# A change to a kernel

A Trainium2 kernel in raw Bass. Each change is traced through the code before it is run; then its result is given, and at the end why.

## The inputs

The reference program's inputs, by name, type and shape:

~~~text
x: float32 [16, 512, 128]
adj: int32 [16, 512, 512]
L0_gnn_W: float32 [128, 128]
L0_gnn_a_1: float32 [128, 1]
L0_gnn_a_2: float32 [128, 1]
L0_gnn_a_12: float32 [128, 128]
L0_gnn_W_1: float32 [128, 128]
L0_gnn_W_2: float32 [128, 128]
L0_ffn_gate_w: float32 [128, 16]
L0_ffn_gate_b: float32 [16]
L0_ffn_w1: float32 [16, 128, 256]
L0_ffn_b1: float32 [16, 256]
L0_ffn_w2: float32 [16, 256, 128]
L0_ffn_b2: float32 [16, 128]
L0_ffn_gamma: float32 [128]
L0_ffn_beta: float32 [128]
~~~

## The kernel

This version passes the check below. Parts that the changes do not touch are left out, as marked.

~~~python
from contextlib import ExitStack
import concourse.bass as bass
from concourse import mybir
F32 = mybir.dt.float32
BF16 = mybir.dt.bfloat16
I32 = mybir.dt.int32
U32 = mybir.dt.uint32
ALU = mybir.AluOpType
ACT = mybir.ActivationFunctionType
AX_X = mybir.AxisListType.X
P = 128
ALPHA = 0.2
# ... lines 13 to 15 left out
def graph_attention_and_routed_experts(nc, x, adj, W, a_1, a_2, a_12, W_1, W_2, gate_w, gate_b, w1, b1, w2, b2,
                                       gamma, beta, out):
    G, N, D = x.shape
    TPG = N // P
    TILES = G * TPG
    TOK = G * N
    E, _, F = w1.shape
    FC = F // P
    K = 2
    assert D == P and N == 512 and FC == 2 and E == 16
    META = 2
    ROW = D + META
    BIN = TOK + P
    PAD_ROW = E * BIN
# ... lines 30 to 34 left out
    bins = nc.dram_tensor("expert_bins", (PAD_ROW + P, ROW), F32, kind="Internal").ap()
    results = nc.dram_tensor("expert_results", (TOK * K, D), F32, kind="Internal").ap()
    with ExitStack() as ctx:
        def sb(name, shape, dt=F32):
            return ctx.enter_context(nc.sbuf_tensor(name, shape, dt))
        def sem(name):
            return ctx.enter_context(nc.semaphore(name))
        bank = [ctx.enter_context(nc.psum_tensor(f"bank{i}", [P, 512], F32)) for i in range(8)]
        ident = sb("ident", [P, P])
        ident_bf = sb("ident_bf", [P, P], BF16)
        ones_bf = sb("ones_bf", [P, P], BF16)
        before_bf = sb("before_bf", [P, P], BF16)
# ... lines 47 to 58 left out
        M_sb = sb("M_sb", [P, D])
        u1 = sb("u1", [P, 1])
        u2 = sb("u2", [P, 1])
        W21 = sb("W21", [P, 2 * D])
        gate_sb = sb("gate_sb", [P, E])
# ... lines 64 to 71 left out
        x_sb = sb("x_sb", [P, TILES, D])
        xn_all = sb("xn_all", [P, TILES, D])
        token2 = sb("token2", [P, TILES])
        ay4 = sb("ay4", [P, TILES])
        row_min = sb("row_min", [P, TPG])
        row_sum = sb("row_sum", [P, TILES])
        gap = sb("gap", [P, TILES])
        with ExitStack() as graph_only:
            adj_sb = graph_only.enter_context(nc.sbuf_tensor("adj_sb", [P, TPG, N], I32))
            no_edge = graph_only.enter_context(nc.sbuf_tensor("no_edge", [P, TPG, N], BF16))
            prob = graph_only.enter_context(nc.sbuf_tensor("prob", [P, TPG, N], F32))
        yy = sb("yy", [P, 2, TPG, K * D])
        acc = sb("acc", [P, 2, TPG, D])
# ... lines 85 to 93 stand in the diff
        zneg = sb("zneg", [P, TPG, D])
        rinv = sb("rinv", [P, TPG])
        bn = sb("bn", [P, 2 * TPG, 6])
        mv = sb("mv", [P, 2 * TPG, 2])
# ... lines 98 to 105 stand in the diff
        top_no = sb("top_no", [P, TPG, 8], U32)
        chosen = sb("chosen", [P, TPG, K])
        onehot = sb("onehot", [P, TPG * K, E])
        member = sb("member", [P, TPG, E], BF16)
        base = sb("base", [P, E])
        place = sb("place", [P, TPG, E])
        picked = sb("picked", [P, TPG * K, E])
# ... lines 113 to 134 left out
        s_early, s_gnn_w, s_late, s_const = sem("early_loaded"), sem("gnn_weights_loaded"), sem("late_loaded"), sem("constants_made")
        s_wt, s_wt_sb = sem("setup_matmul_done"), sem("setup_copied")
        s_x, s_adj = sem("x_loaded"), sem("adj_loaded")
        s_mask = sem("mask_made")
        s_bn, s_bn1, s_bn2 = sem("first_stats_made"), sem("feat_stats_made"), sem("row_stats_made")
        s_mv1, s_mv2 = sem("feat_variances_made"), sem("row_variances_made")
        s_rs1, s_rs2 = sem("feat_rstd_made"), sem("row_rstd_made")
        s_row_out, s_row_kept, s_slots = sem("row_out_copied"), sem("row_kept"), sem("slot_steps")
        s_pow = [sem("feat_rstd_step"), sem("row_rstd_step")]
        s_feat, s_x2n = sem("feat_made"), sem("rows_made")
        s_ft, s_ft_sb = sem("featT_done"), sem("featT_copied")
        s_qt, s_qt_sb = sem("qT_done"), sem("qT_copied")
        s_small, s_ay, s_logit = sem("ay_done"), sem("ay_copied"), sem("logits_done")
        s_hv, s_hv_sb = sem("vh_done"), sem("vh_copied")
        s_s, s_relu, s_em, s_exp = sem("scores_done"), sem("relu_made"), sem("masked_logits_made"), sem("prob_made")
        s_pt, s_pta, s_ptd = sem("probT_done"), sem("probT_even_copied"), sem("probT_odd_copied")
        s_pv, s_z, s_zneg, s_e = sem("pv_done"), sem("z_made"), sem("zneg_made"), sem("elu_exp_made")
        s_zs = sem("z_steps")
        s_x2t, s_x2t_sb = sem("x2T_done"), sem("x2T_copied")
        s_gate = sem("gate_steps")
        s_member, s_rank, s_slot = sem("member_made"), sem("rank_done"), sem("slots_made")
        s_bin = sem("rows_in_bins")
        s_tab, s_tab_done, s_pad = sem("table_steps"), sem("table_made"), sem("padding_written")
        s_padrow = sem("pad_tile_written")
        s_xg = [sem(f"tokens_loaded_{u}") for u in range(TU)]
        s_tx, s_xgt = sem("xgT_done"), sem("xgT_copied")
        s_wc, s_mm1, s_hr = sem("w1_copied"), sem("hidden_done"), sem("hidden_relu_made")
        s_mm2, s_y = sem("expert_out_done"), sem("expert_out_made")
        s_sc = [sem(f"results_scattered_{u}") for u in range(TU)]
        s_gap, s_w = sem("gate_exp_made"), sem("weight_steps")
        s_yy = [sem(f"results_loaded_{u}") for u in range(2)]
        s_fin, s_fmv, s_frs, s_fn, s_fo = sem("final_steps"), sem("final_var"), sem("final_rstd"), sem("final_scaled"), sem("final_made")
        s_out = [sem(f"out_stored_{u}") for u in range(2)]
        s_settled = {name: sem(f"waited_{name}") for name in ("Pool", "DVE")}
        def wait_for(eng, s, value):
            if not isinstance(value, int) or value > 0:
                eng.wait_ge(s, value)
        def settle(eng):
            eng.sem_inc(s_settled[eng.engine.name], 1)
        def tiles_of(array, k):
            return array[:, k * TPG:(k + 1) * TPG] if isinstance(k, int) else array[:, bass.ds(k * TPG, TPG)]
        def tile_at(array, k, i):
            t = k * TPG + i
            return array[:, bass.ds(t, 1)] if not isinstance(t, int) else array[:, t:t + 1]
        class Steps:
            def __init__(self, eng, s, turn, each):
                self.eng, self.s, self.turn, self.each, self.n = eng, s, turn, each, 0
            def did(self, ins):
                ins.then_inc(self.s, 1)
                self.n += 1
            def wait(self):
                self.eng.wait_ge(self.s, self.turn * self.each + self.n)
# ... lines 187 to 198 stand in the diff
        def int_registers(eng, table, at, n, high):
            named[0] += 1
            regs = [eng.alloc_register(f"{table.name}_{named[0]}_{i}") for i in range(n)]
            eng.reg_load(regs, table[0:1, bass.ds(at, n)] if not isinstance(at, int) else table[0:1, at:at + n])
            out = [nc.s_assert_within(eng.snap(r), 0, high, skip_runtime_bounds_check_because="made from counts")
                   for r in regs]
            return out, regs
        def free_registers(eng, regs):
            for r in regs:
# ... lines 208 to 215 stand in the diff
            x_v = x.rearrange("g (i p) d -> g p i d", p=P)
# ... lines 217 to 234 stand in the diff
            sp.wait_ge(s_tab, 1)
            for e0 in range(0, E, 8):
                at, regs = int_registers(sp, base_i, e0, 8, PAD_ROW)
                for e in range(8):
                    sp.dma_start(bins[bass.ds(at[e], P), :], pad_rows[:, :]).then_inc(s_pad, 16)
                free_registers(sp, regs)
            sp.wait_ge(s_pad, 16 * E)
            sp.wait_ge(s_tab_done, 1)
            sp.wait_ge(s_bin, 16 * K * TILES)
            def loads(k):
                at, regs = int_registers(sp, first_row_i, k * TU, TU, PAD_ROW)
                for u in range(TU):
                    t = k * TU + u
                    wait_for(sp, s_tx, t - TU + 1)
                    wait_for(sp, s_y, t - TU + 1)
                    sp.dma_start(xg[:, u, :], bins[bass.ds(at[u], P), :]).then_inc(s_xg[u], 16)
                free_registers(sp, regs)
            loads(0)
            with sp.Fori(1, TURNS) as k:
                loads(k)
            for u in range(TU):
                sp.wait_ge(s_sc[u], 16 * TURNS)
            res_v = results.rearrange("(g i p k) d -> g p i (k d)", g=G, p=P, k=K)
            out_v = out.rearrange("g (i p) d -> g p i d", p=P)
            def load_results(h, b):
                g = h * 2 + b
                wait_for(sp, s_fn, g - 1)
                src = res_v[g] if isinstance(g, int) else res_v[bass.ds(g, 1)].rearrange("a p i d -> p (a i) d")
                sp.dma_start(yy[:, b, :, :], src).then_inc(s_yy[b], 16)
            def store(h, b):
                g = h * 2 + b
                wait_for(sp, s_fo, g + 1)
                dst = out_v[g] if isinstance(g, int) else out_v[bass.ds(g, 1)].rearrange("a p i d -> p (a i) d")
                sp.dma_start(dst, outn[:, b, :, :]).then_inc(s_out[b], 16)
# ... lines 269 to 276 left out
            for b in range(2):
                sp.wait_ge(s_out[b], 16 * (G // 2))
        @block.gpsimd
        def _(pool):
# ... lines 281 to 301 left out
            nc.gpsimd.iota(token2[:, :], [[K * P, TILES]], base=0, channel_multiplier=K,
                           allow_small_or_imprecise_dtypes=True).then_inc(s_const, 1)
            def rstds(o, n, made, done):
                pool.wait_ge(made, n)
                settle(pool)
                nc.gpsimd.tensor_scalar(var_eps[:, o:o + TPG], mv[:, o:o + TPG, 1:2].rearrange("p a b -> p (a b)"), EPS,
                                        None, ALU.add).then_inc(s_pow[o // TPG], 1)
# ... lines 309 to 330 stand in the diff
                    pool.wait_ge(s_y, k * TU + u + 1)
                    settle(pool)
                    nc.gpsimd.indirect_dma_start(results, bass.IndirectOffsetOnAxis(ap=dest[:, u:u + 1], axis=0),
                                                 y[:, u, :], None, bounds_check=TOK * K - 1,
                                                 oob_is_err=False).then_inc(s_sc[u], 16)
            with pool.Fori(0, TURNS) as k:
                scatter_results(k)
            def final_rstd(g):
                pool.wait_ge(s_fmv, g + 1)
                settle(pool)
                nc.gpsimd.tensor_scalar(var_eps[:, 0:TPG], mv[:, 0:TPG, 1:2].rearrange("p a b -> p (a b)"), EPS, None,
                                        ALU.add).then_inc(s_pow[0], 1)
                pool.wait_ge(s_pow[0], g + G + 1)
                nc.gpsimd.tensor_tensor(rstd[:, 0:TPG], var_eps[:, 0:TPG], half[:, 0:TPG], ALU.pow).then_inc(s_frs, 1)
# ... lines 345 to 347 left out
        def _(act):
            def bcast(v, n):
                return v.rearrange("(a n) -> a n", a=1).to_broadcast((P, n))
            for dst, src in ((W_sb[:, :], W), (a12_sb[:, :], a_12), (a1_sb[:, :], a_1), (a2_sb[:, :], a_2),
                             (W21[:, 0:D], W_2), (W21[:, D:2 * D], W_1), (gate_sb[:, :], gate_w),
                             (b1_rows[:, :], b1.rearrange("e (c p) -> (e c) p", p=P)),
                             (gate_bias[:, :], bcast(gate_b, E))):
                act.dma_start(dst, src).then_inc(s_gnn_w, 16)
            act.dma_start(w1_sb[:, :].rearrange("p (e f) -> p e f", e=E), w1.rearrange("e p f -> p e f")).then_inc(s_late, 16)
            act.dma_start(w2_sb[:, :].rearrange("p (a d) -> p a d", d=D),
                          w2.rearrange("e (c p) d -> p (e c) d", p=P)).then_inc(s_late, 16)
            act.dma_start(b2_all[:, :], bcast(b2.rearrange("e d -> (e d)"), E * D)).then_inc(s_late, 16)
# ... lines 360 to 367 stand in the diff
            def relu(k, i):
                act.wait_ge(s_s, k * TPG + i + 1)
                if i == 0:
                    act.wait_ge(s_ay, k + 1)
                nc.scalar.activation(relu4[:, i % 2, :], bank[i % 2][:, :], ACT.Relu, bias=tile_at(ay4, k, i),
                                     scale=4.0).then_inc(s_relu, 1)
            def exps(k, i):
# ... lines 375 to 420 stand in the diff
            nc.scalar.activation(wexp[:, :], gap[:, :], ACT.Exp).then_inc(s_gap, 1)
            def x_copy(t, u):
                act.wait_ge(s_tx, t + 1)
                wait_for(act, s_mm1, t - 1)
                nc.scalar.copy(xgT[:, u % 2, :], bank[u % 2][:, 0:P]).then_inc(s_xgt, 1)
            def ffn(k, last=False):
# ... lines 427 to 446 left out
        def _(pe):
            mm = nc.tensor.matmul
            pe.wait_ge(s_const, 1)
            pe.wait_ge(s_gnn_w, 16 * 9)
            nc.tensor.transpose(bank[0][:, 0:P], W_sb[:, :], ident[:, :])
            nc.tensor.transpose(bank[0][:, P:2 * P], a12_sb[:, :], ident[:, :])
            nc.tensor.transpose(bank[0][:, 2 * P:2 * P + E * FC], b1_rows[:, :], ident[0:E * FC, 0:E * FC]).then_inc(s_wt, 1)
            pe.wait_ge(s_wt_sb, 3)
            mm(bank[1][:, 0:D], a12T[:, :], WT[:, :], start=True, stop=True)
            mm(bank[1][:, D:D + 1], WT[:, :], a1_sb[:, :], start=True, stop=True)
            mm(bank[1][:, D + 1:D + 2], WT[:, :], a2_sb[:, :], start=True, stop=True).then_inc(s_wt, 1)
# ... lines 458 to 539 stand in the diff
            def x_transpose(t, k, u):
                pe.wait_ge(s_xg[u], 16 * (k + 1))
                nc.tensor.transpose(bank[u % 2][:, 0:P], xg[:, u, 0:D], ident[:, :]).then_inc(s_tx, 1)
            def ffn(k, first=False, last=False):
                no, regs = int_registers(pe, expert_i, k * TU, TU + BEFORE, E - 1)
# ... lines 545 to 578 left out
        def _(dve):
# ... lines 580 to 591 left out
            def xt(k, i):
                t = k * TPG + i
                return x_sb[:, t, :] if isinstance(t, int) else x_sb[:, bass.ds(t, 1), :].rearrange("p a d -> p (a d)")
            def xg_of(k):
                return x_sb[:, k * TPG:(k + 1) * TPG, :] if isinstance(k, int) else x_sb[:, bass.ds(k * TPG, TPG), :]
            def mask(k):
                dve.wait_ge(s_adj, 16 * (k + 1))
                wait_for(dve, s_s, k * TPG)
                V.tensor_scalar(no_edge[:, :, :], adj_sb[:, :, :], 0.0, NEG_INF, ALU.is_le, ALU.mult).then_inc(s_mask, 1)
            def stats(k, o, s_stats, s_made):
                settle(dve)
                for i in range(TPG):
                    last = V.bn_stats(bn[:, o + i, :], xt(k, i))
                last.then_inc(s_stats, 1)
                dve.wait_ge(s_stats, k + 1)
                settle(dve)
                for i in range(TPG):
                    last = V.bn_aggr(mv[:, o + i, :], bn[:, o + i, :])
# ... lines 610 to 684 stand in the diff
                s.did(V.tensor_tensor(logit[:, :, :], bank[7][:, E:E + TPG * E].rearrange("p (a e) -> p a e", a=TPG),
                                      gate_bias[:, :].rearrange("p (a e) -> p a e", a=1).to_broadcast((P, TPG, E)), ALU.add))
                s.wait()
                settle(dve)
                for i in range(TPG):
                    last = V.max(top[:, i, :], logit[:, i, :])
                s.did(last)
                s.wait()
                settle(dve)
                for i in range(TPG):
                    V.max_index(top_no[:, i, :], top[:, i, :], logit[:, i, :])
                s.did(V.tensor_tensor(tiles_of(gap, g), top[:, :, 1:2].rearrange("p a b -> p (a b)"),
                                      top[:, :, 0:1].rearrange("p a b -> p (a b)"), ALU.subtract))
                s.wait()
                s.did(V.tensor_copy(chosen[:, :, :], top_no[:, :, 0:K]))
                s.wait()
                V.tensor_copy(row[:, :, D:D + 1].rearrange("p a b -> p (a b)"), tiles_of(token2, g))
                V.tensor_copy(row[:, :, D + 1:D + 2], chosen[:, :, 0:1])
                s.did(V.tensor_tensor(onehot[:, :, :],
                                      expert_no[:, :].rearrange("p (a e) -> p a e", a=1).to_broadcast((P, TPG * K, E)),
                                      chosen[:, :, :].rearrange("p a b -> p (a b)").rearrange("p (a b) -> p a b", b=1).to_broadcast((P, TPG * K, E)),
                                      ALU.is_equal))
                s.wait()
# ... lines 708 to 714 stand in the diff
                                      base[:, :].rearrange("p (a e) -> p a e", a=1).to_broadcast((P, TPG, E)), ALU.add))
                s.wait()
                for j in range(K):
                    V.tensor_tensor(picked[:, :, :].rearrange("p (a k) e -> p a k e", k=K)[:, :, j, :],
                                          onehot[:, :, :].rearrange("p (a k) e -> p a k e", k=K)[:, :, j, :],
                                          place[:, :, :], ALU.mult)
                s.did(V.tensor_tensor(base[:, :], base[:, :], bank[7][:, (TPG + 1) * E:(TPG + 2) * E], ALU.add))
# ... lines 722 to 728 stand in the diff
            turns(dve, body)
            tb = Steps(dve, s_tab, 0, 999)
            dve.wait_ge(s_slots, G * SLOT_STEPS)
            tb.did(V.tensor_copy(base_i[:, :], base[:, :]))
            tb.did(V.tensor_tensor(cnt[:, :], base[:, :], bin_start[:, :], ALU.subtract))
            tb.wait()
            tb.did(V.tensor_scalar(cnt_i[:, :], cnt[:, :], float(P - 1), None, ALU.add))
# ... lines 736 to 769 left out
            def out_of(t, u, e, tn):
# ... lines 771 to 775 left out
                V.tensor_tensor(y[:, u, :], bank[6 + u % 2][:, 0:D], b2_all[:, bass.ds(e * D, D)], ALU.add).then_inc(s_y, 1)
            def w1_copy(t, u, e):
                wait_for(dve, s_mm1, t - 3)
                V.tensor_copy(w1_cur[:, u % 4, :], w1_sb[:, bass.ds(e * F, F)]).then_inc(s_wc, 1)
# ... lines 780 to 801 left out
            V.tensor_scalar(wsum[:, :], wexp[:, :], 1.0, None, ALU.add).then_inc(s_w, 1)
            dve.wait_ge(s_w, 1)
            V.reciprocal(wt[:, 0, :], wsum[:, :]).then_inc(s_w, 1)
            dve.wait_ge(s_w, 2)
            V.tensor_tensor(wt[:, 1, :], wexp[:, :], wt[:, 0, :], ALU.mult).then_inc(s_w, 1)
            dve.wait_ge(s_w, 3)
            def final(h, b):
# ... lines 809 to 811 left out
                for j in range(K):
                    if j:
                        s.wait()
                    for i in range(TPG):
# ... lines 816 to 818 left out
                        ins = V.scalar_tensor_tensor(out=acc[:, 0, i, :], in0=yy[:, b, i, j * D:(j + 1) * D], scalar=wc,
                                                     in1=prev, op0=ALU.mult, op1=ALU.add)
                        if j == K - 1 and i == TPG - 1:
                            ins.then_inc(s_fn, 1)
# ... lines 823 to 845 left out
                V.tensor_tensor(outn[:, b, :, :], outn[:, b, :, :], xg_of(g), ALU.add).then_inc(s_fo, 1)
# ... lines 847 to 869 left out
~~~

## The check

Each version is built for the chip and then run in the instruction-level simulator with its race detector on. The run must end, and the outputs must be finite and agree with the reference within bounds. A version can fail by a data race, a semaphore race, a deadlock, NaN or inf, wrong values, a read of memory that it has not written, or a refusal by the build. The simulator fills memory that was never written with NaN and refuses most reads of bytes that still belong to an earlier tile.

## Change 1, to the kernel above

~~~diff
--- before.py
+++ after.py
@@ -85,9 +85,9 @@
         outn = sb("outn", [P, 2, TPG, D])
         fill = sb("fill", [P, 2 * N])
         feat = sb("feat", [P, TPG, D])
-        featT = sb("featT", [P, N])
-        qT = sb("qT", [P, N])
-        vh = sb("vh", [P, TPG, 2 * D])
+        featT = sb("featT", [P, 2, N])
+        qT = sb("qT", [P, 2, N])
+        vh = sb("vh", [P, 2, TPG, 2 * D])
         relu4 = sb("relu4", [P, 2, N])
         probT = sb("probT", [P, 2, N])
         z = sb("z", [P, TPG, D])
@@ -98,8 +98,8 @@
         var_eps = sb("var_eps", [P, 2 * TPG])
         rstd = sb("rstd", [P, 2 * TPG])
         row = sb("row", [P, TPG, ROW])
-        row_out = sb("row_out", [P, TPG, ROW])
-        slots = sb("slots", [P, TPG, K], U32)
+        row_out = sb("row_out", [P, 2, TPG, ROW])
+        slots = sb("slots", [P, 2, TPG, K], U32)
         x2T = sb("x2T", [P, N])
         logit = sb("logit", [P, TPG, E])
         top = sb("top", [P, TPG, 8])
@@ -187,12 +187,13 @@
             def end(self):
                 assert self.n == self.each, (self.n, self.each)
         def turns(eng, body):
-            for k in range(3):
-                body(k)
-            with eng.Fori(3, G - 1) as k:
-                body(k)
-            for k in range(G - 1, G + 3):
-                body(k)
+            for k in range(-2, 4):
+                body(k, k % 2)
+            with eng.Fori(2, G // 2 - 1) as h:
+                for b in range(2):
+                    body(h * 2 + b, b)
+            for k in range(G - 2, G + 3):
+                body(k, k % 2)
         def has(k, back):
             return not isinstance(k, int) or 0 <= k - back < G
         named = [0]
@@ -208,8 +209,8 @@
                 eng.free_register(r)
         GATE_STEPS, SLOT_STEPS = 5, 2
         def bin_wait(eng, g):
-            if not isinstance(g, int) or g > 0:
-                eng.wait_ge(s_bin, 16 * K * TPG * g)
+            if not isinstance(g, int) or g > 1:
+                eng.wait_ge(s_bin, 16 * K * TPG * (g - 1))
         block = ctx.enter_context(nc.Block())
         @block.sync
         def _(sp):
@@ -217,18 +218,20 @@
             adj_v = adj.rearrange("g (i p) j -> g p i j", p=P)
             sp.dma_start(x_sb[:, 0:TPG, :], x_v[0]).then_inc(s_x, 16)
             sp.dma_start(adj_sb[:, :, :], adj_v[0]).then_inc(s_adj, 16)
-            sp.wait_ge(s_x, 16)
-            sp.dma_start(x_sb[:, TPG:2 * TPG, :], x_v[1]).then_inc(s_x, 16)
+            for g in range(1, 3):
+                sp.wait_ge(s_x, 16 * g)
+                sp.dma_start(x_sb[:, g * TPG:(g + 1) * TPG, :], x_v[g]).then_inc(s_x, 16)
             def load_adj(g):
                 sp.wait_ge(s_mask, g)
                 src = adj_v[g] if isinstance(g, int) else adj_v[bass.ds(g, 1)].rearrange("a p i j -> p (a i) j")
                 sp.dma_start(adj_sb[:, :, :], src).then_inc(s_adj, 16)
-            with sp.Fori(1, G - 1) as g:
+            with sp.Fori(1, G - 2) as g:
                 load_adj(g)
-                sp.wait_ge(s_x, 16 * g + 16)
-                sp.dma_start(x_sb[:, bass.ds((g + 1) * TPG, TPG), :],
-                             x_v[bass.ds(g + 1, 1)].rearrange("a p i d -> p (a i) d")).then_inc(s_x, 16)
-            load_adj(G - 1)
+                sp.wait_ge(s_x, 16 * g + 32)
+                sp.dma_start(x_sb[:, bass.ds((g + 2) * TPG, TPG), :],
+                             x_v[bass.ds(g + 2, 1)].rearrange("a p i d -> p (a i) d")).then_inc(s_x, 16)
+            for g in range(G - 2, G):
+                load_adj(g)
             sp.wait_ge(s_const, 1)
             sp.dma_start(bins[PAD_ROW:PAD_ROW + P, :], pad_rows[:, :]).then_inc(s_padrow, 16)
             sp.wait_ge(s_padrow, 16)
@@ -309,22 +312,24 @@
                 pool.wait_ge(s_pow[o // TPG], n)
                 nc.gpsimd.tensor_tensor(rstd[:, o:o + TPG], var_eps[:, o:o + TPG], half[:, o:o + TPG],
                                         ALU.pow).then_inc(done, 1)
-            def scatter_rows(g):
-                pool.wait_ge(s_slot, g + 1)
-                pool.wait_ge(s_row_out, g + 1)
-                settle(pool)
-                for i in range(TPG):
+            def scatter_rows(g, b, tiles):
+                if tiles[0] == 0:
+                    pool.wait_ge(s_slot, g + 1)
+                    pool.wait_ge(s_row_out, g + 1)
+                    settle(pool)
+                for i in tiles:
                     for j in range(K):
-                        nc.gpsimd.indirect_dma_start(bins, bass.IndirectOffsetOnAxis(ap=slots[:, i, j:j + 1], axis=0),
-                                                     row_out[:, i, :], None).then_inc(s_bin, 16)
-            def body(k):
-                if has(k, -1):
-                    rstds(0, k + 2, s_mv1, s_rs1)
+                        nc.gpsimd.indirect_dma_start(bins, bass.IndirectOffsetOnAxis(ap=slots[:, b, i, j:j + 1], axis=0),
+                                                     row_out[:, b, i, :], None).then_inc(s_bin, 16)
+            def body(k, b):
                 if has(k, 3):
-                    scatter_rows(k - 3)
-                if has(k, 1):
-                    rstds(TPG, k, s_mv2, s_rs2)
-            rstds(0, 1, s_mv1, s_rs1)
+                    scatter_rows(k - 3, 1 - b, range(0, TPG // 2))
+                if has(k, 2):
+                    rstds(TPG, k - 1, s_mv2, s_rs2)
+                if has(k, 3):
+                    scatter_rows(k - 3, 1 - b, range(TPG // 2, TPG))
+                if has(k, -2):
+                    rstds(0, k + 3, s_mv1, s_rs1)
             turns(pool, body)
             def scatter_results(k):
                 for u in range(TU):
@@ -360,8 +365,8 @@
             act.dma_start(gamma_all[:, :], bcast(gamma, D)).then_inc(s_late, 16)
             act.dma_start(beta_all[:, :], bcast(beta, D)).then_inc(s_late, 16)
             act.preload_act_table(ACT.Exp)
-            def pt_copy(k, i):
-                n = (k - 1) * TPG + i
+            def pt_copy(g, i):
+                n = g * TPG + i
                 act.wait_ge(s_pt, n + 1)
                 wait_for(act, s_pv, n - 1)
                 nc.scalar.copy(probT[:, 0, :], bank[2][:, :]).then_inc(s_pta, 1)
@@ -375,46 +380,48 @@
                 act.wait_ge(s_em, k * TPG + i + 1)
                 nc.scalar.activation(prob[:, i, :], prob[:, i, :], ACT.Exp, bias=row_min[:, i:i + 1], scale=-1.0,
                                      accum_out=tile_at(row_sum, k, i)).then_inc(s_exp, 1)
-            def body(k):
-                if has(k, 0):
-                    act.wait_ge(s_ft, k + 1)
-                    wait_for(act, s_hv, 2 * k)
-                    nc.scalar.copy(featT[:, :], bank[4][:, :]).then_inc(s_ft_sb, 1)
-                    act.wait_ge(s_qt, k + 1)
-                    wait_for(act, s_s, k * TPG)
-                    nc.scalar.activation(qT[:, :], bank[5][:, :], ACT.Identity, bias=u1[:, :]).then_inc(s_qt_sb, 1)
-                if has(k, 1):
-                    pt_copy(k, 0)
+            def body(k, b):
+                if has(k, 1):
+                    pt_copy(k - 1, 0)
                 if has(k, 0):
                     relu(k, 0)
+                if has(k, 2):
+                    act.wait_ge(s_zneg, k - 1)
+                    nc.scalar.activation(zneg[:, :, :], zneg[:, :, :], ACT.Exp).then_inc(s_e, 1)
+                if has(k, 0):
                     relu(k, 1)
                     exps(k, 0)
+                if has(k, 3):
+                    act.wait_ge(s_member, k - 2)
+                    bin_wait(act, k - 3)
+                    nc.scalar.copy(row_out[:, 1 - b, :, :], row[:, :, :]).then_inc(s_row_out, 1)
+                    nc.scalar.copy(tiles_of(xn_all, k - 3), row[:, :, 0:D]).then_inc(s_row_kept, 1)
+                if has(k, 0):
+                    for pair in range(2):
+                        act.wait_ge(s_hv, 2 * k + pair + 1)
+                        if pair == 0:
+                            wait_for(act, s_z, k - 1)
+                        nc.scalar.copy(vh[:, b, 2 * pair:2 * pair + 2, :].rearrange("p a b -> p (a b)"),
+                                       bank[4 + pair][:, :]).then_inc(s_hv_sb, 1)
+                if has(k, 1):
+                    pt_copy(k - 1, 2)
+                if has(k, 0):
+                    relu(k, 2)
+                    exps(k, 1)
+                if has(k, -1):
+                    act.wait_ge(s_ft, k + 2)
+                    nc.scalar.copy(featT[:, 1 - b, :], bank[4][:, :]).then_inc(s_ft_sb, 1)
+                if has(k, 0):
+                    relu(k, 3)
+                    exps(k, 2)
+                if has(k, -1):
+                    act.wait_ge(s_qt, k + 2)
+                    nc.scalar.activation(qT[:, 1 - b, :], bank[5][:, :], ACT.Identity, bias=u1[:, :]).then_inc(s_qt_sb, 1)
                 if has(k, 2):
                     act.wait_ge(s_x2t, k - 1)
                     nc.scalar.copy(x2T[:, :], bank[7][:, :]).then_inc(s_x2t_sb, 1)
-                if has(k, 1):
-                    pt_copy(k, 2)
-                if has(k, 0):
-                    exps(k, 1)
-                    relu(k, 2)
-                    relu(k, 3)
-                    exps(k, 2)
-                if has(k, 2):
-                    act.wait_ge(s_member, k - 1)
-                    bin_wait(act, k - 2)
-                    nc.scalar.copy(row_out[:, :, :], row[:, :, :]).then_inc(s_row_out, 1)
-                    nc.scalar.copy(tiles_of(xn_all, k - 2), row[:, :, 0:D]).then_inc(s_row_kept, 1)
                 if has(k, 0):
                     exps(k, 3)
-                    for pair in range(2):
-                        act.wait_ge(s_hv, 2 * k + pair + 1)
-                        if pair == 0:
-                            wait_for(act, s_z, k)
-                        nc.scalar.copy(vh[:, 2 * pair:2 * pair + 2, :].rearrange("p a b -> p (a b)"),
-                                       bank[4 + pair][:, :]).then_inc(s_hv_sb, 1)
-                if has(k, 1):
-                    act.wait_ge(s_zneg, k)
-                    nc.scalar.activation(zneg[:, :, :], zneg[:, :, :], ACT.Exp).then_inc(s_e, 1)
             act.wait_ge(s_wt_sb, 4)
             turns(act, body)
             act.wait_ge(s_gate, G * GATE_STEPS)
@@ -458,82 +465,96 @@
             pe.wait_ge(s_wt_sb, 6)
             mm(bank[2][:, 0:D], WT[:, :], C_sb[:, :], start=True, stop=True).then_inc(s_wt, 1)
             pe.wait_ge(s_wt_sb, 7)
-            def prob_transposes(k, i):
-                n = (k - 1) * TPG + i
-                pe.wait_ge(s_exp, n + 1)
-                wait_for(pe, s_ptd if i % 2 else s_pta, (k - 1) * 2 + i // 2)
+            def prob_transposes(g, i):
+                pe.wait_ge(s_exp, g * TPG + i + 1)
+                wait_for(pe, s_ptd if i % 2 else s_pta, g * 2 + i // 2)
                 for c in range(TPG):
                     last = nc.tensor.transpose(bank[2 + i % 2][:, c * P:(c + 1) * P], prob[:, i, c * P:(c + 1) * P],
                                                ident[:, :])
                 last.then_inc(s_pt, 1)
-            def scores(k, i):
+            def scores(k, b, i):
                 if i == 0:
                     pe.wait_ge(s_mask, k + 1)
                     pe.wait_ge(s_qt_sb, k + 1)
                 wait_for(pe, s_em, k * TPG + i - 1)
                 mm(bank[i % 2][:, :], ident_bf[:, :], no_edge[:, i, :], start=True, stop=False)
-                mm(bank[i % 2][:, :], qT[:, i * P:(i + 1) * P], featT[:, :], start=False, stop=True).then_inc(s_s, 1)
-            def values(k, i):
+                mm(bank[i % 2][:, :], qT[:, b, i * P:(i + 1) * P], featT[:, b, :], start=False, stop=True).then_inc(s_s, 1)
+            def values(g, b, i):
                 if i == 0:
-                    wait_for(pe, s_z, k - 1)
-                    pe.wait_ge(s_hv_sb, 2 * k)
-                pe.wait_ge(s_ptd if i % 2 else s_pta, (k - 1) * 2 + i // 2 + 1)
+                    wait_for(pe, s_z, g)
+                    pe.wait_ge(s_hv_sb, 2 * g + 2)
+                pe.wait_ge(s_ptd if i % 2 else s_pta, g * 2 + i // 2 + 1)
                 for c in range(TPG):
-                    last = mm(bank[6][:, i * P:(i + 1) * P], probT[:, i % 2, c * P:(c + 1) * P], vh[:, c, 0:D],
+                    last = mm(bank[6][:, i * P:(i + 1) * P], probT[:, i % 2, c * P:(c + 1) * P], vh[:, b, c, 0:D],
                               start=(c == 0), stop=(c == TPG - 1))
                 last.then_inc(s_pv, 1)
-            def body(k):
-                if has(k, 0):
-                    pe.wait_ge(s_feat, k + 1)
-                    wait_for(pe, s_hv_sb, 2 * k - 1)
+            def ranks(g):
+                pe.wait_ge(s_member, g + 1)
+                for a in range(TPG + 1):
+                    o = bank[7][:, E * (a + 1):E * (a + 2)]
+                    for c in range(a):
+                        last = mm(o, ones_bf[:, :], member[:, c, :], start=(c == 0), stop=(a == TPG and c == a - 1))
+                    if a < TPG:
+                        last = mm(o, before_bf[:, :], member[:, a, :], start=(a == 0), stop=True)
+                last.then_inc(s_rank, 1)
+            def body(k, b):
+                if has(k, 1):
+                    prob_transposes(k - 1, 0)
+                if has(k, 0):
+                    scores(k, b, 0)
+                if has(k, 3):
+                    ranks(k - 3)
+                if has(k, 1):
+                    prob_transposes(k - 1, 1)
+                if has(k, 0):
+                    scores(k, b, 1)
+                    for i in range(TPG):
+                        last = mm(bank[4 + i // 2][:, (i % 2) * 2 * D:(i % 2 + 1) * 2 * D],
+                                  featT[:, b, i * P:(i + 1) * P], W21[:, :], start=True, stop=True)
+                        if i % 2:
+                            last.then_inc(s_hv, 1)
+                if has(k, 1):
+                    values(k - 1, 1 - b, 0)
+                    prob_transposes(k - 1, 2)
+                if has(k, 0):
+                    scores(k, b, 2)
+                if has(k, 1):
+                    values(k - 1, 1 - b, 1)
+                if has(k, -1):
+                    pe.wait_ge(s_feat, k + 2)
+                    wait_for(pe, s_hv_sb, 2 * k + 1)
                     for i in range(TPG):
                         last = nc.tensor.transpose(bank[4][:, i * P:(i + 1) * P], feat[:, i, :], ident[:, :])
                     last.then_inc(s_ft, 1)
-                if has(k, 3):
-                    pe.wait_ge(s_member, k - 2)
-                    for a in range(TPG + 1):
-                        o = bank[7][:, E * (a + 1):E * (a + 2)]
-                        for c in range(a):
-                            last = mm(o, ones_bf[:, :], member[:, c, :], start=(c == 0), stop=(a == TPG and c == a - 1))
-                        if a < TPG:
-                            last = mm(o, before_bf[:, :], member[:, a, :], start=(a == 0), stop=True)
-                    last.then_inc(s_rank, 1)
-                if has(k, 0):
-                    pe.wait_ge(s_ft_sb, k + 1)
-                    wait_for(pe, s_hv_sb, 2 * k)
-                    mm(bank[5][:, :], M_sb[:, :], featT[:, :], start=True, stop=True).then_inc(s_qt, 1)
-                    wait_for(pe, s_member, k - 2)
+                if has(k, 1):
+                    prob_transposes(k - 1, 3)
+                if has(k, 0):
+                    scores(k, b, 3)
+                if has(k, 1):
+                    values(k - 1, 1 - b, 2)
+                if has(k, -1):
+                    pe.wait_ge(s_ft_sb, k + 2)
+                    wait_for(pe, s_hv_sb, 2 * k + 2)
+                    mm(bank[5][:, :], M_sb[:, :], featT[:, 1 - b, :], start=True, stop=True).then_inc(s_qt, 1)
                     wait_for(pe, s_slot, k - 2)
-                    wait_for(pe, s_ay, k)
+                    wait_for(pe, s_ay, k + 1)
                     for i in range(TPG):
-                        last = mm(bank[7][:, i:i + 1], featT[:, i * P:(i + 1) * P], u2[:, :], start=True, stop=True)
+                        last = mm(bank[7][:, i:i + 1], featT[:, 1 - b, i * P:(i + 1) * P], u2[:, :], start=True, stop=True)
                     last.then_inc(s_small, 1)
-                for i in range(TPG):
-                    if has(k, 1):
-                        prob_transposes(k, i)
-                    if has(k, 0):
-                        scores(k, i)
-                    if i == 2 and has(k, 2):
-                        pe.wait_ge(s_x2t_sb, k - 1)
-                        for c in range(TPG):
-                            last = mm(bank[7][:, E * (c + 1):E * (c + 2)], x2T[:, c * P:(c + 1) * P], gate_sb[:, :],
-                                      start=True, stop=True)
-                        last.then_inc(s_logit, 1)
-                    if has(k, 1):
-                        values(k, i)
-                    if i == 1 and has(k, 2):
-                        pe.wait_ge(s_x2n, k - 1)
-                        pe.wait_ge(s_ay, min(k + 1, G) if isinstance(k, int) else k + 1)
-                        wait_for(pe, s_slot, k - 2)
-                        for c in range(TPG):
-                            last = nc.tensor.transpose(bank[7][:, c * P:(c + 1) * P], row[:, c, 0:D], ident[:, :])
-                        last.then_inc(s_x2t, 1)
-                if has(k, 0):
-                    for i in range(TPG):
-                        last = mm(bank[4 + i // 2][:, (i % 2) * 2 * D:(i % 2 + 1) * 2 * D], featT[:, i * P:(i + 1) * P],
-                                  W21[:, :], start=True, stop=True)
-                        if i % 2:
-                            last.then_inc(s_hv, 1)
+                if has(k, 1):
+                    values(k - 1, 1 - b, 3)
+                if has(k, 2):
+                    pe.wait_ge(s_x2n, k - 1)
+                    pe.wait_ge(s_ay, min(k + 2, G) if isinstance(k, int) else k + 2)
+                    wait_for(pe, s_slot, k - 2)
+                    for c in range(TPG):
+                        last = nc.tensor.transpose(bank[7][:, c * P:(c + 1) * P], row[:, c, 0:D], ident[:, :])
+                    last.then_inc(s_x2t, 1)
+                    pe.wait_ge(s_x2t_sb, k - 1)
+                    for c in range(TPG):
+                        last = mm(bank[7][:, E * (c + 1):E * (c + 2)], x2T[:, c * P:(c + 1) * P], gate_sb[:, :],
+                                  start=True, stop=True)
+                    last.then_inc(s_logit, 1)
             turns(pe, body)
             pe.wait_ge(s_late, 16 * 5)
             pe.wait_ge(s_tab_done, 1)
@@ -610,75 +631,77 @@
                 last.then_inc(s_made, 1)
             V.memset(mv[:, :, :], 1.0).then_inc(s_bn, 1)
             dve.wait_ge(s_bn, 1)
-            dve.wait_ge(s_x, 16)
-            stats(0, 0, s_bn1, s_mv1)
-            mask(0)
-            dve.wait_ge(s_rs1, 1)
-            for i in range(TPG):
-                ins = V.tensor_scalar(feat[:, i, :], xt(0, i), mv[:, i, 0:1], rstd[:, i:i + 1], ALU.subtract, ALU.mult)
-            ins.then_inc(s_feat, 1)
-            def body(k):
-                if has(k, 3):
-                    slot(k - 3)
-                if has(k, 0):
-                    dve.wait_ge(s_small, k + 1)
-                    V.tensor_scalar(tiles_of(ay4, k), bank[7][:, 0:TPG], 4.0, None, ALU.mult).then_inc(s_ay, 1)
-                for i in range(TPG):
-                    if has(k, 0):
-                        dve.wait_ge(s_relu, k * TPG + i + 1)
-                        wait_for(dve, s_pt, (k - 1) * TPG + i + 1)
-                        settle(dve)
-                        V.tensor_tensor_reduce(prob[:, i, :], bank[i % 2][:, :], relu4[:, i % 2, :], -ALPHA, 3e38,
-                                               ALU.add, ALU.min, row_min[:, i:i + 1]).then_inc(s_em, 1)
-                    if has(k, 1) and i % 2 == 0:
-                        n = (k - 1) * TPG + i + 1
-                        dve.wait_ge(s_pt, n + 1)
-                        wait_for(dve, s_pv, n - 1)
-                        V.tensor_copy(probT[:, 1, :], bank[3][:, :]).then_inc(s_ptd, 1)
-                    if i == 0 and has(k, -1):
-                        dve.wait_ge(s_x, 16 * (k + 2))
-                        stats(k + 1, 0, s_bn1, s_mv1)
-                    if i == 2 and has(k, -1):
-                        dve.wait_ge(s_rs1, k + 2)
-                        dve.wait_ge(s_ft, k + 1)
-                        for c in range(TPG):
-                            last = V.tensor_scalar(feat[:, c, :], xt(k + 1, c), mv[:, c, 0:1], rstd[:, c:c + 1],
-                                                   ALU.subtract, ALU.mult)
-                        last.then_inc(s_feat, 1)
-                    if i == 2 and has(k, 2):
-                        gate(k - 2)
-                if has(k, 1):
-                    zs = Steps(dve, s_zs, k - 1, 3)
-                    dve.wait_ge(s_exp, k * TPG)
-                    zs.did(V.reciprocal(rinv[:, :], tiles_of(row_sum, k - 1)))
+            def scores(k, i):
+                if has(k, 0):
+                    dve.wait_ge(s_relu, k * TPG + i + 1)
+                    wait_for(dve, s_pt, (k - 1) * TPG + i + 1)
+                    settle(dve)
+                    V.tensor_tensor_reduce(prob[:, i, :], bank[i % 2][:, :], relu4[:, i % 2, :], -ALPHA, 3e38,
+                                           ALU.add, ALU.min, row_min[:, i:i + 1]).then_inc(s_em, 1)
+            def pt_copy(g, i):
+                n = g * TPG + i
+                dve.wait_ge(s_pt, n + 1)
+                wait_for(dve, s_pv, n - 1)
+                V.tensor_copy(probT[:, 1, :], bank[3][:, :]).then_inc(s_ptd, 1)
+            def body(k, b):
+                if has(k, 2):
+                    g = k - 2
+                    zs = Steps(dve, s_zs, g, 3)
+                    dve.wait_ge(s_pv, (g + 1) * TPG)
+                    zs.did(V.reciprocal(rinv[:, :], tiles_of(row_sum, g)))
                     zs.wait()
-                    dve.wait_ge(s_pv, k * TPG)
                     for i in range(TPG):
                         last = V.scalar_tensor_tensor(out=z[:, i, :], in0=bank[6][:, i * P:(i + 1) * P],
-                                                      scalar=rinv[:, i:i + 1], in1=vh[:, i, D:2 * D], op0=ALU.mult,
+                                                      scalar=rinv[:, i:i + 1], in1=vh[:, b, i, D:2 * D], op0=ALU.mult,
                                                       op1=ALU.add)
                     last.then_inc(s_z, 1)
-                    dve.wait_ge(s_z, k)
+                    dve.wait_ge(s_z, g + 1)
                     V.tensor_scalar(zneg[:, :, :], z[:, :, :], 0.0, None, ALU.min).then_inc(s_zneg, 1)
-                    zs.did(V.scalar_tensor_tensor(out=z[:, :, :], in0=z[:, :, :], scalar=0.0, in1=xg_of(k - 1),
+                scores(k, 0)
+                if has(k, 2):
+                    zs.did(V.scalar_tensor_tensor(out=z[:, :, :], in0=z[:, :, :], scalar=0.0, in1=xg_of(g),
                                                   op0=ALU.max, op1=ALU.add))
-                if has(k, -1):
-                    mask(k + 1)
-                if has(k, 1):
-                    dve.wait_ge(s_e, k)
+                if has(k, 3):
+                    slot(k - 3, 1 - b)
+                scores(k, 1)
+                if has(k, 1):
+                    pt_copy(k - 1, 1)
+                if has(k, 2):
+                    dve.wait_ge(s_e, g + 1)
                     zs.wait()
-                    zs.did(V.scalar_tensor_tensor(out=xg_of(k - 1), in0=zneg[:, :, :], scalar=-1.0, in1=z[:, :, :],
+                    zs.did(V.scalar_tensor_tensor(out=xg_of(g), in0=zneg[:, :, :], scalar=-1.0, in1=z[:, :, :],
                                                   op0=ALU.add, op1=ALU.add))
                     zs.wait()
                     zs.end()
-                    stats(k - 1, TPG, s_bn2, s_mv2)
-                    dve.wait_ge(s_rs2, k)
-                    wait_for(dve, s_row_out, k - 1)
-                    wait_for(dve, s_row_kept, k - 1)
+                    stats(g, TPG, s_bn2, s_mv2)
+                scores(k, 2)
+                if has(k, -2):
+                    dve.wait_ge(s_x, 16 * (k + 3))
+                    stats(k + 2, 0, s_bn1, s_mv1)
+                if has(k, 2):
+                    dve.wait_ge(s_rs2, g + 1)
+                    wait_for(dve, s_row_out, g)
+                    wait_for(dve, s_row_kept, g)
                     for i in range(TPG):
-                        last = V.tensor_scalar(row[:, i, 0:D], xt(k - 1, i), mv[:, TPG + i, 0:1],
+                        last = V.tensor_scalar(row[:, i, 0:D], xt(g, i), mv[:, TPG + i, 0:1],
                                                rstd[:, TPG + i:TPG + i + 1], ALU.subtract, ALU.mult)
                     last.then_inc(s_x2n, 1)
+                scores(k, 3)
+                if has(k, 1):
+                    pt_copy(k - 1, 3)
+                if has(k, -1):
+                    dve.wait_ge(s_small, k + 2)
+                    V.tensor_scalar(tiles_of(ay4, k + 1), bank[7][:, 0:TPG], 4.0, None, ALU.mult).then_inc(s_ay, 1)
+                    mask(k + 1)
+                if has(k, -2):
+                    dve.wait_ge(s_rs1, k + 3)
+                    wait_for(dve, s_ft, k + 2)
+                    for c in range(TPG):
+                        last = V.tensor_scalar(feat[:, c, :], xt(k + 2, c), mv[:, c, 0:1], rstd[:, c:c + 1],
+                                               ALU.subtract, ALU.mult)
+                    last.then_inc(s_feat, 1)
+                if has(k, 2):
+                    gate(k - 2)
             def gate(g):
                 s = Steps(dve, s_gate, g, GATE_STEPS)
                 dve.wait_ge(s_logit, g + 1)
@@ -708,7 +731,7 @@
                 oh = onehot[:, :, :].rearrange("p (a k) e -> p a k e", k=K)
                 V.tensor_tensor(member[:, :, :], oh[:, :, 0, :], oh[:, :, 1, :], ALU.add).then_inc(s_member, 1)
                 s.end()
-            def slot(g):
+            def slot(g, b):
                 s = Steps(dve, s_slots, g, SLOT_STEPS)
                 dve.wait_ge(s_rank, g + 1)
                 s.did(V.tensor_tensor(place[:, :, :], bank[7][:, E:(TPG + 1) * E].rearrange("p (a e) -> p a e", a=TPG),
@@ -722,7 +745,7 @@
                 s.wait()
                 bin_wait(dve, g)
                 with nc.allow_low_precision(reason="summed in float32; row numbers are whole"):
-                    V.tensor_reduce(slots[:, :, :].rearrange("p a k -> p (a k)"), picked[:, :, :], AX_X,
+                    V.tensor_reduce(slots[:, b, :, :].rearrange("p a k -> p (a k)"), picked[:, :, :], AX_X,
                                     ALU.add).then_inc(s_slot, 1)
                 s.end()
             dve.wait_ge(s_const, 1)
~~~

### Trace

1. The diff, in order.
- Buffers: `featT`, `qT`, `vh`, `row_out` and `slots` gain a leading 2. Growth per partition is 2048 + 2048 + 4096 + 2080 + 32 = 10304 bytes.
- `turns`: k = -2..3, then pairs from h = 2 (k = 4..G-3), then G-2..G+2, each with parity b.
- `bin_wait`: the threshold drops from `16*K*TPG*g` to `16*K*TPG*(g-1)`, for g > 1.
- SP: x runs three groups ahead (`s_x`); `load_adj` is split differently (`s_adj`, `s_mask`).
- Pool: `scatter_rows` is in two halves around `rstds`, all on `s_bin`.
- ACT: the body is reordered; copies go to `featT[1-b]`, `qT[1-b]`, `vh[b]`, `row_out[1-b]`.
- PE: the body is reordered over banks 0-7; `ranks` becomes a function; the featT/qT/ay work for k+1 sits in body k.
- DVE: the body is reordered; z is for k-2, stats and feat for k+2, ay and mask for k+1; `slot` takes b.

2. Space and the overlay. `adj_sb` 8192 + `no_edge` 4096 + `prob` 8192 = 20480 bytes. After them `yy` 8192, `acc` 4096, `outn` 4096 and `fill` 4096 also make 20480, so the grown `featT` still starts past `prob`. Many allocations are left out, so the total cannot be formed.

3. Loop ranges. In the dynamic part k is 4..G-3, so k-3 >= 1 and k+2 <= G-1; every `has` returning True is right there for even G. In Python -2 % 2 = 0 and -1 % 2 = 1, so the parities agree.

4. SP. The first trips wait 16 and 32 and issue x groups 1 and 2. At g = 1 the wait is 48 and x 3 is issued; at g = G-3 it is 16(G-1) and x G-1 is issued. Each wait covers every x load issued so far, so no count is ambiguous. DVE at k = 0 waits `s_x` 48 for group 2, already issued. x g+2 is issued after mask g-1, made in body g-2, and is used in body g. No cycle.

5. Start-up. DVE at k = -2 makes stats 0; Pool runs `rstds(0, 1, ...)`; feat 0 follows. PE at k = -1 waits `s_feat` 1, transposes, then waits `s_ft_sb` 1; ACT at k = -1 supplies featT and qT into half 1-b = 0. ay 0 and mask 0 follow `s_small` 1. At k = 0, `scores(0, 0, 0)` waits `s_qt_sb` 1 and `s_mask` 1 and reads half 0. All are met.

6. featT, qT and banks 4 and 5. Can ACT overwrite `featT[1-b]` while group k-1 is still read? ACT waits `s_ft` k+2, set by transposes issued after all matmuls of body k-1; the Trainium skill's page on TensorE says MATMULs complete in program order. That closes it, and qT likewise. Bank 4 takes featT transposes only after `s_hv_sb` 2k+1, bank 5 takes M only after 2k+2, and the vh matmuls follow `s_ft_sb` k+1 (waited in body k-1) and `s_qt_sb` k+1.

7. vh, bank 6 and z. ACT writes `vh[b]` after `s_z` k-1, which is z of group k-2, the last reader of that half. PE `values(k-1, 1-b, 0)` waits `s_z` k-1 before writing bank 6, and `s_hv_sb` 2k for its half. z waits `s_pv` 4(k-1), which covers both reads of vh and the exps sums behind `row_sum`.

8. Bank 7. `ranks(k-3)` waits `s_member` k-2, after gate read the logits. The ay matmuls wait `s_slot` k-2, after slot's two reads of the bank. x2T waits `s_ay` min(k+2, G), and the logits wait `s_x2t_sb` k-1. No engine pair overlaps in the bank.

9. Is there a cycle at a middle trip, k = 6? DVE z 4 needs `s_pv` 20, from PE body 5. PE `values(5, ...)` needs that z and `s_hv_sb` 12. ACT copies vh 6 after `row_out` 3, which needs `s_member` 4 from DVE body 5. PE featT 7 needs `s_feat` 8 from DVE body 5. `s_small` 8 needs `slot(3)`, earlier in DVE body 6. x2T needs `s_x2n` 5 and `s_ay` 8, both before `gate(4)` on DVE. Pool's rstd 4 comes after half of scatter 3, whose slots precede stats 4 on DVE. Every edge points back. At k = G+2 only slot, ranks, row_out, the `xn_all` copy and scatter of G-1 remain; these close too.

10. `probT`, `prob` and `relu4`. `pt_copy` n waits `s_pv` n-1, so values n-2 has read that half. The prob row is rewritten after `s_pt` 4(k-1)+i+1. Scores wait `s_em` 4k+i-1, so bank i%2 and `relu4[i%2]` are free.

11. Row buffers. ACT writes `row_out[:, 1 - b]` for g = k-3, and DVE writes `slots[:, b]` inside `slot(k-3, 1-b)`; Pool reads the same half. The only guard against the earlier scatters of that half, group g-2, is `bin_wait`. At g = 3 it is `wait_ge(s_bin, 16*2*4*2)` = 256, meant as groups 0 and 1 complete (8 DMAs of 16 each per group).

12. Can group 2 add to `s_bin` before that wait passes? Pool's `scatter_rows(2, ...)` runs in body 5 after `s_slot` 3 and `s_row_out` 3. `slot(2)` and `row_out` 2 waited only for `s_bin` 128, that is group 0. Pool itself never waits on `s_bin` between scatters. So groups 1 and 2 may both be in flight, all incrementing one semaphore, when ACT or DVE waits for 256 on behalf of group 1.

13. Does the one queue save it? The Trainium skill's page "DMA: Bandwidth & Descriptors" says that a DMA's semaphore counts up to 16 engines finishing independently, and that two DMAs in flight on one semaphore can let a later one's early completions fill the count for the earlier. It asks for one semaphore per in-flight slot. With 128 from group 0, 120 from group 1 and 8 from group 2 the wait for 256 passes while a group 1 scatter is incomplete. `row_out` and `slots` half 1 are then rewritten under it.

14. Is there another order? The old threshold for g = 3 was 384, all 24 DMAs issued so far, with group 3 held back until it passed; that was exact. Now `s_slot`, `s_row_out`, `s_member` and `s_settled` say nothing of DMA completion, and SP's total wait on `s_bin` comes after everything. Nothing closes it, and it repeats for every g >= 3. At g = 2 the wait for 128 can already be met by group 1's increments, since `bin_wait` for g = 1 no longer waits.

15. Weighing. Loops, parities, banks and the new halves close; no cycle was found. The fault is the partial count on `s_bin`, a wait that increments of different scatters can meet; the possible overwrite of `row_out` or `slots` is its consequence and ranks second. The values may well come out right in simulation, so a detector strict about shared DMA counts should stop it first, at g = 2. The remaining doubt is whether the detector treats scatters on one Pool queue as ordered. The forecast is a semaphore race.

Verdict before the run: it fails with a semaphore race (chance of passing: 22 in 100).

### Result

The version failed with a semaphore race.

~~~text
SemaphoreRace: Activation (I-1151) waits for semaphore $150 rows_in_bins >= 128, which can be met by Pool (I-489) (incremented it to 16), Pool (I-492) (incremented it to 32), Pool (I-495) (incremented it to 48), Pool (I-498) (incremented it to 64), Pool (I-506) (incremented it to 80), Pool (I-509) (incremented it to 96), Pool (I-512) (incremented it to 112), Pool (I-515) (incremented it to 128) and also by Pool (I-535) (incremented it to 144), Pool (I-538) (incremented it to 160), Pool (I-541) (incremented it to 176), Pool (I-544) (incremented it to 192), Pool (I-554) (incremented it to 208), Pool (I-557) (incremented it to 224), Pool (I-560) (incremented it to 240), Pool (I-563) (incremented it to 256): on hardware the wait may pass after either.
~~~

## Trying a fix

Steps 11 to 14 found this fault, and step 14 gives the g = 2 case. The message's Activation wait is `bin_wait(act, k - 3)` for 128; its Pool increments to 128 are group 0's, those from 144 to 256 group 1's. Each half of the buffers needs its own semaphore.

~~~diff
--- before.py
+++ after.py
@@ -154,5 +154,5 @@
         s_gate = sem("gate_steps")
         s_member, s_rank, s_slot = sem("member_made"), sem("rank_done"), sem("slots_made")
-        s_bin = sem("rows_in_bins")
+        s_bin = [sem(f"rows_in_bins_{u}") for u in range(2)]
         s_tab, s_tab_done, s_pad = sem("table_steps"), sem("table_made"), sem("padding_written")
         s_padrow = sem("pad_tile_written")
@@ -209,7 +209,7 @@
                 eng.free_register(r)
         GATE_STEPS, SLOT_STEPS = 5, 2
-        def bin_wait(eng, g):
+        def bin_wait(eng, g, half):
             if not isinstance(g, int) or g > 1:
-                eng.wait_ge(s_bin, 16 * K * TPG * (g - 1))
+                eng.wait_ge(s_bin[half], 8 * K * TPG * (g - half))
         block = ctx.enter_context(nc.Block())
         @block.sync
@@ -244,5 +244,6 @@
             sp.wait_ge(s_pad, 16 * E)
             sp.wait_ge(s_tab_done, 1)
-            sp.wait_ge(s_bin, 16 * K * TILES)
+            for u in range(2):
+                sp.wait_ge(s_bin[u], 16 * K * TPG * (G // 2))
             def loads(k):
                 at, regs = int_registers(sp, first_row_i, k * TU, TU, PAD_ROW)
@@ -321,5 +322,5 @@
                     for j in range(K):
                         nc.gpsimd.indirect_dma_start(bins, bass.IndirectOffsetOnAxis(ap=slots[:, b, i, j:j + 1], axis=0),
-                                                     row_out[:, b, i, :], None).then_inc(s_bin, 16)
+                                                     row_out[:, b, i, :], None).then_inc(s_bin[b], 16)
             def body(k, b):
                 if has(k, 3):
@@ -394,5 +395,5 @@
                 if has(k, 3):
                     act.wait_ge(s_member, k - 2)
-                    bin_wait(act, k - 3)
+                    bin_wait(act, k - 3, 1 - b)
                     nc.scalar.copy(row_out[:, 1 - b, :, :], row[:, :, :]).then_inc(s_row_out, 1)
                     nc.scalar.copy(tiles_of(xn_all, k - 3), row[:, :, 0:D]).then_inc(s_row_kept, 1)
@@ -744,5 +745,5 @@
                 s.did(V.tensor_tensor(base[:, :], base[:, :], bank[7][:, (TPG + 1) * E:(TPG + 2) * E], ALU.add))
                 s.wait()
-                bin_wait(dve, g)
+                bin_wait(dve, g, b)
                 with nc.allow_low_precision(reason="summed in float32; row numbers are whole"):
                     V.tensor_reduce(slots[:, b, :, :].rearrange("p a k -> p (a k)"), picked[:, :, :], AX_X,
~~~

For group g, `8 * K * TPG * (g - half)` counts every earlier group of its half, 128 each. Group g's own scatters wait for `s_slot` and `s_row_out`, which follow both waits, so no uncounted increment can meet either. Groups 2 and 3 wait for 128, and SP waits for both totals. The risks are one more semaphore, a use of `s_bin` in a left-out line, and a second fault in the reordered bodies; none shows in the printed orders. Chance of passing: 82 in 100.

The patched version passed the check.

The pass confirms that the wait per half closes the reported race and that no second fault the check can see was hidden; the patched version was not run on a chip. The patch cures the fault and keeps the overlap of two groups, for one more semaphore. Holding each group's scatters in `scatter_rows` until the previous group's count is full would also do, but gives up that overlap.

## Why change 1 failed

The rule is in the Trainium skill's page "DMA: Bandwidth & Descriptors": a count shared by DMAs in flight, while it is short of all their increments, does not say which of them finished. In the kernel before the change, the threshold `16 * K * TPG * g` covered every scatter issued so far, and the next group was held behind that wait.

A chip could be harmed: early completions of a later DMA can fill the count, so `row_out` or `slots` may be rewritten under an unfinished scatter (not run).

The trace in hindsight. The trace's forecast was right. Step 14 decided it: "At g = 2 the wait for 128 can already be met by group 1's increments" is the wait that was reported, and steps 12 and 13 give the mechanism and hold. Step 2 leaves the space total open because allocations are left out; the result shows that the build accepted it. The result also settles step 15's doubt for this wait: in judging it, the checker does not treat the increments of `s_bin` by scatters on one Pool queue as ordered. The secondary hazard, `row_out` or `slots` rewritten early, is absent from the patched version, whose waits are exact per half.

To carry over. When a buffer filled or drained by DMAs goes from one copy to two and the wait threshold is lowered by one group, check whether DMAs of the newer group can increment the same semaphore before the counted ones have all arrived and before the wait has passed. If so, give each half its own semaphore, or hold the newer group back until the older count is full.
